# A change to a kernel

A Trainium2 kernel in raw Bass. Each change is traced through the code before it is run; then its result is given, and at the end why.

## The inputs

The reference program's inputs, by name, type and shape:

~~~text
L0_attn_x: float32 [16, 256, 128]
L0_attn_w_norm: float32 [128]
L0_attn_W_in: float32 [128, 384]
L0_attn_lambda_log: float32 [128]
L0_attn_W_out: float32 [128, 128]
L0_ffn_weight: float32 [128, 128]
L0_ffn_disha: float32 [64, 128]
L1_attn_time_mix_k: float32 [128]
L1_attn_time_mix_v: float32 [128]
L1_attn_time_mix_r: float32 [128]
L1_attn_time_decay: float32 [128]
L1_attn_time_first: float32 [128]
L1_attn_Wk: float32 [128, 128]
L1_attn_Wv: float32 [128, 128]
L1_attn_Wr: float32 [128, 128]
L1_attn_Wo: float32 [128, 128]
L1_attn_ln_w: float32 [128]
L1_attn_ln_b: float32 [128]
L1_ffn_ln1_w: float32 [128]
L1_ffn_ln1_b: float32 [128]
L1_ffn_ln2_w: float32 [128]
L1_ffn_ln2_b: float32 [128]
L1_ffn_conv_w: float32 [128, 1, 3]
L1_ffn_attn_w: float32 [128, 384]
L1_ffn_proj_w: float32 [128, 128]
L1_ffn_router_w: float32 [128, 4]
L1_ffn_expert_wv: float32 [4, 128, 1024]
L1_ffn_expert_proj: float32 [4, 512, 128]
~~~

## The kernel

This version passes the check below. Parts that the changes do not touch are left out, as marked.

~~~python
from contextlib import ExitStack
import concourse.bass as bass
from concourse import mybir
F32 = mybir.dt.float32
BF16 = mybir.dt.bfloat16
I32 = mybir.dt.int32
U32 = mybir.dt.uint32
ALU = mybir.AluOpType
ACT = mybir.ActivationFunctionType
AX_X = mybir.AxisListType.X
ds = bass.ds
P = 128
B, T, C = 16, 256, 128
TOK = B * T
NT = TOK // P
CH = 512
NCH = TOK // CH
TPC = CH // P
SPC = CH // T
H, D = 16, 8
E, FF = 4, 512
FB = FF // P
GROUPS_G = 2
GT = NT // GROUPS_G
GB = GT + E - 1
NB = GROUPS_G * GB
LN_EPS, RMS_EPS = 1e-5, 1e-6
SCALE = float(D) ** -0.5
Q_PART = (0, 0, 0, 1, 1, 2)
K_PART = (0, 1, 2, 0, 1, 0)
MAX_ROW = 96
LANES = 4
PARAMS = ["w_norm", "lambda_log", "mix_k", "mix_v", "mix_r", "decay", "first", "ln_w", "ln_b",
          "ln1_w", "ln1_b", "ln2_w", "ln2_b", "conv0", "conv1", "conv2"]
GROUPS = ((0, 0, 4), (0, 4, 4), (1, 0, 8), (0, 8, 4), (0, 12, 4), (1, 8, 8))
NG = len(GROUPS)
NS = 12
class Signal:
    def __init__(self, sem, per=1):
        self.sem, self.per = sem, per
    def start(self, eng):
        eng.sem_inc(self.sem, 2 * self.per)
    def done(self, c, n=None):
        return (c + 2) * self.per + (self.per if n is None else n)
    def freed(self, c):
        return (c + 1) * self.per
class Fixed:
    def __init__(self, sem):
        self.sem = sem
class Lanes:
    def __init__(self, sems, per):
        self.sems, self.per = sems, per
    def start(self, eng):
        for s in self.sems:
            eng.sem_inc(s, self.per)
    def wait_done(self, eng, u, turn):
        eng.wait_ge(self.sems[u], (turn + 2) * self.per)
    def wait_freed(self, eng, u, turn):
        eng.wait_ge(self.sems[u], (turn + 1) * self.per)
def run_steps(eng, n, step, lag, period=2, peel=1):
    lo = max((lag + period - 1) // period, peel) * period
    hi = lo + (n - lo) // period * period
    def fixed(s):
        step(s, lambda l: (s - l, (s - l) % period, (s - l) // period), lambda l: 0 <= s - l < n)
    for s in range(lo):
        fixed(s)
    if hi > lo:
        with eng.Fori(0, (hi - lo) // period) as i:
            for w in range(lo, lo + period):
                step(i * period + w,
                     lambda l: (i * period + (w - l), (w - l) % period, i + (w - l) // period),
                     lambda l: True)
    for s in range(hi, n + lag):
        fixed(s)
START = {k: [n * NCH + (n > 0) + c for c in range(NCH)] for n, k in enumerate("ABCD")}
START["F"] = [c // 4 * 7 + c % 4 for c in range(NCH)]
START["G"] = [c // 4 * 7 + 6 + c % 4 // 2 for c in range(NCH)]
def dense(parts):
    steps = {}
    for n, (stage, lag, part) in enumerate(parts):
        for c in range(NCH):
            steps.setdefault(START[stage][c] + lag, []).append((n, c, part))
    for s in sorted(steps):
        for _, c, part in sorted(steps[s], key=lambda a: a[:2]):
            part(c, c % 2, c // 2)
def in_turn(eng, n, parts, period=2, peel=1):
    def step(s, at, live):
        for lag, part in parts:
            if live(lag):
                part(*at(lag))
    run_steps(eng, n, step, max(lag for lag, _ in parts), period, peel)
def model_kernel(nc, x_in, params_in, w_in, w_out, w_ffn, disha2, w_kvr, w_o, w_qk, w_v, w_proj,
                 w_router, w_up, w_down, ident_in, rope_in, mask_in, pick_in, before_in, block_in, code_in, out):
    x_tiles = x_in.rearrange("(n p) c -> p n c", p=P)
    qk_dram = nc.dram_tensor("qk_parts", [2, 3, P, TOK], BF16, kind="Internal").ap()
    sorted_in, sorted_res = ([nc.dram_tensor(f"{name}{g}", [GB * P, w], F32, kind="Internal").ap()
                              for g in range(GROUPS_G)] for name, w in (("sorted_in", C), ("sorted_res", C + 1)))
    with ExitStack() as ctx:
        def sb(name, shape, dt=F32):
            return ctx.enter_context(nc.sbuf_tensor(name, shape, dt))
        def sem(name):
            return ctx.enter_context(nc.semaphore(name))
        def signal(name, per=1):
            return Signal(sem(name), per)
        X = sb("X", [P, NT, C])
        XR = sb("XR", [P, NT, C + 1])
        XRES = XR[:, :, 0:C]
        codes = sb("codes", [P, NT])
        Y = sb("Y", [P, NT, C])
        V = sb("V", [P, NT, C])
        XA = V
# ... lines 112 to 121 left out
        DISHA = sb("DISHA", [P, C])
# ... lines 123 to 138 left out
        ones = sb("ones", [P, T])
        xs = sb("xs", [P, 2, TPC, C])
        xT = sb("xT", [P, 2, CH])
        ta, tr, gv, ga, rv, uu, y = (sb(k, [P, 2, CH]) for k in ("ta", "tr", "gv", "ga", "rv", "uu", "y"))
# ... lines 143 to 151 left out
        QS = stack_q[:].bitcast(BF16).rearrange("p (l h t) -> p l h t", l=LANES, h=H)
# ... lines 153 to 155 left out
        KS = stack_k[:].bitcast(BF16).rearrange("p (l h t) -> p l h t", l=LANES, h=H)
        Vx = sb("Vx", [P, 2, 2, H, 32])
        Pt = mix[:].rearrange("p u n t -> p (u n t)")[:, 0:2048].rearrange("p (u n) -> p u n", u=2)
        M = sb("M", [P, 2, 2, H])
# ... lines 160 to 163 left out
        HN = Y
        used = [0]
        def late(*shape):
            n = 1
            for k in shape:
                n *= k
            a = stack_k[:, used[0]:used[0] + n]
            used[0] += n
            if len(shape) == 1:
                return a
            names = "abc"[:len(shape)]
            return a.rearrange(f"p ({' '.join(names)}) -> p {' '.join(names)}",
                               **{k: v for k, v in zip(names, shape)})
# ... lines 177 to 181 left out
        before = sb("before", [P, P])
        before_b, ones_b = (sb(k, [P, P], BF16) for k in ("before_b", "ones_b"))
# ... lines 184 to 193 left out
        ps = ctx.enter_context(nc.psum_tensor("ps", [P, 8, 512], F32))
        def par(name):
            k = PARAMS.index(name)
            return params[:, k:k + 1]
# ... lines 198 to 205 left out
        N_POOL = 7
        stat_v = sem("stat_v")
        s_xs = signal("s_xs")
        s_new = signal("s_new")
# ... lines 210 to 249 left out
        summed = sem("summed")
        zeroed = sem("zeroed")
        s_turnG, s_xTG, s_rt, s_lg = (signal(k) for k in ("s_turnG", "s_xTG", "s_rt", "s_lg"))
        s_cnt = sem("s_cnt")
        route_v = sem("route_v")
# ... lines 255 to 259 left out
        s_bT, s_hT, s_up, s_silu, s_glu, s_gT, s_gTc, s_dn, s_yc = (
            signal(k) for k in ("s_bT", "s_hT", "s_up", "s_silu", "s_glu", "s_gT", "s_gTc", "s_dn", "s_yc"))
# ... lines 262 to 264 left out
        NEW0 = {k: NCH * n for n, k in enumerate("ABCF")}
        TWICE = "ACD"
        source = {"A": X, "B": X, "C": X, "D": X, "G": XA}
        def out_bank(stage, u):
            return 7 - u if stage in "BF" else 7
        def scaled(stage, c):
            s, n = (s_xsC, c) if stage == "C" else (s_xs, XS0[stage] + c)
            return s.sem, s.done(n)
        FACTORS = {"A": 15, "B": 14, "C": 15, "D": 15, "G": 14}
        factors_c = [2 * (FACTORS["A"] + FACTORS["B"]) + (h + 1) * FACTORS["C"] for h in range(2)]
        ONE_HOT = [6 + g * (17 + E) for g in range(GROUPS_G)]
        ROUTED = [17 + g * (17 + E) for g in range(GROUPS_G)]
        block = ctx.enter_context(nc.Block())
        @block.sync
        def _(sp):
# ... lines 280 to 284 left out
            def store_parts(c, u, turn):
                for n in range(2):
                    sp.wait_ge(s_lo.sem, s_lo.done(c, n + 1))
                    sp.dma_start(qk_dram[n, :, :, ds(c * CH, CH)].rearrange("a p t -> p a t"),
                                 kq[:, u, n, :, :]).then_inc(s_st.sems[u], 16)
# ... lines 290 to 293 left out
            def load_stack(b, u, turn):
                if not isinstance(b, int) or b >= LANES:
                    sp.wait_ge(s_ST.sem, s_ST.done(b - LANES))
                for n, (dst, split) in enumerate(((QS, Q_PART), (KS, K_PART))):
                    for k, part in enumerate(split):
                        sp.dma_start(
                            dst[D * k:D * (k + 1), u, :, :],
                            qk_dram[n, part, :, ds(b * T, T)].rearrange("(h d) t -> d h t", d=D),
                        ).then_inc(s_ldst.sems[u], 16)
            def first_stacks(c, u, turn):
                if c * SPC >= LANES:
                    return
                if c == 0:
                    sp.wait_ge(prep_pool, N_POOL)
                    sp.wait_ge(zeroed, 32 * GROUPS_G)
                s_st.wait_done(sp, u, turn)
                for b in range(c * SPC, (c + 1) * SPC):
                    load_stack(b, b % LANES, b // LANES)
            def other_stacks(b, u, turn):
                if not isinstance(b, int) or b >= LANES:
                    load_stack(b, u, turn)
            def max_rows(b, u, turn):
                sp.wait_ge(s_mp.sem, s_mp.done(b))
                for r in range(2):
                    sp.dma_start(QS[MAX_ROW + r:MAX_ROW + r + 1, u, :, :], mp[:, u, r, :])\
                      .then_inc(s_mrow.sems[u], 16)
# ... lines 320 to 326 left out
            def block_rows(tensors, k):
                return tensors[k // GB][k % GB * P:(k % GB + 1) * P, :]
            for s in range(NB + 2):
                if s < NB:
                    u = s % LANES
                    if s % GB == 0:
                        sp.wait_ge(scattered[s // GB], 16 * GT)
                    sp.wait_ge(s_bT.sem, s_bT.done(s - LANES) if s >= LANES else 2)
                    sp.dma_start(hs[:, u, :], block_rows(sorted_in, s)).then_inc(s_hs.sems[u], 16)
                if s >= 2:
                    k = s - 2
                    if k % GB == 0:
                        sp.wait_ge(scattered_res[k // GB], 16 * GT)
                    sp.wait_ge(s_yc.sem, s_yc.done(k - LANES) if k >= LANES else 2)
                    sp.dma_start(res[:, k % LANES, :], block_rows(sorted_res, k)).then_inc(s_lres.sems[k % LANES], 16)
# ... lines 342 to 344 left out
        def _(pool):
# ... lines 346 to 349 left out
            def fill(n):
                if n:
                    pool.wait_ge(prep_pool, n)
                pool.memset(fills[n][0], fills[n][1]).then_inc(prep_pool, 1)
            fill(0)
            fill(1)
            def fill_stacks(c, u, turn):
                if c + 2 < len(fills):
                    fill(c + 2)
            def gates(c, u, turn):
                pool.wait_ge(s_actA.sem, s_actA.done(c, 5))
                pool.wait_ge(s_uu.sem, s_uu.freed(c))
                pool.tensor_tensor(rv[:, u, :], tr[:, u, :], gv[:, u, :], ALU.mult).then_inc(s_rv.sem, 1)
            def shift(c, u, turn):
                pool.wait_ge(s_xT.sem, s_xT.done(TR0["C"] + c))
                pool.wait_ge(s_mix.sem, s_mix.freed(c))
                pool.tensor_tensor(dif[:, u, :].rearrange("p (s t) -> p s t", s=SPC), hp[:, u, :, 2:T + 2],
                                   hp[:, u, :, 1:T + 1], ALU.subtract).then_inc(s_dif.sem, 1)
            def receive(c, u, turn):
                pool.wait_ge(s_kvC.sem, s_kvC.done(c))
                pool.wait_ge(s_sig.sem, s_sig.done(c))
                pool.wait_ge(s_out.sem, s_out.freed(NEW0["C"] + c))
                pool.tensor_tensor(y[:, u, :], sk[:, u, :], rg[:, u, :], ALU.mult).then_inc(s_yC.sem, 1)
            def rotate(c, u, turn):
                for n in range(2):
                    pool.wait_ge(s_rot.sem, s_rot.done(c, 2 * n + 2))
                    pool.wait_ge(s_rem.sem, s_rem.done(c - 1, n + 1))
                    pool.tensor_tensor(full[:, n, :], rot[:, n, 0, :], rot[:, n, 1, :], ALU.add)\
                        .then_inc(s_full.sem, 1)
            def low_parts(c, u, turn):
                s_st.wait_freed(pool, u, turn)
                for n in range(2):
                    pool.wait_ge(s_hi.sem, s_hi.done(c, n + 3))
                    pool.tensor_tensor(kq[:, u, n, 2, :], rem[:, n, :], kq[:, u, n, 1, :], ALU.subtract)\
                        .then_inc(s_lo.sem, 1)
            def keep(stage):
                def part(c, u, turn):
                    pool.wait_ge(*scaled(stage, c))
                    f = r1 if stage == "D" else rp1
                    for n in range(c * TPC, c * TPC + TPC // 2):
                        ins = pool.tensor_scalar(XRES[:, n, :], X[:, n, :], f[:, n:n + 1], mr[:, n:n + 1],
                                                 ALU.mult, ALU.add)
                    ins.then_inc(s_res.sem, 1)
                return part
            dense([("A", 1, gates), ("A", 0, keep("A")), ("B", 0, fill_stacks), ("C", 1, shift), ("C", 0, keep("C")), ("C", 3, receive),
                   ("D", 3, rotate), ("D", 0, keep("D")), ("D", 3, low_parts)])
            def spread_values(b, u, turn):
                pool.wait_ge(s_pv.sem, s_pv.freed(b))
                for kb in range(2):
                    ins = pool.tensor_copy(
                        Vx[:, u % 2, kb, :, 0:D],
                        V[:, ds(b * 2 + kb, 1), :].rearrange("p o (h d) -> p (o h) d", h=H))
                ins.then_inc(s_vx.sem, 1)
            pool.wait_ge(s_v.sem, s_v.done(NCH - 1))
            in_turn(pool, B, [(0, spread_values)])
            def scatter(rows, to, g, t, done):
                pool.indirect_dma_start(
                    out=to[g], out_offset=bass.IndirectOffsetOnAxis(ap=pos[:, t:t + 1], axis=0),
                    in_=rows[:, t, :], in_offset=None).then_inc(done[g], 16)
            def add_streams(g):
                for c in range(g * GT // TPC, (g + 1) * GT // TPC):
                    pool.wait_ge(s_new.sem, s_new.done(NEW0["F"] + c))
                    t = slice(c * TPC, (c + 1) * TPC)
                    pool.tensor_tensor(XRES[:, t, :], X[:, t, :], XA[:, t, :], ALU.add).then_inc(summed, 1)
                pool.wait_ge(summed, (g + 1) * GT // TPC)
            pool.wait_ge(zeroed, 32 * GROUPS_G)
            pool.wait_ge(route_v, ROUTED[0])
            for t in range(GT):
                scatter(HN, sorted_in, 0, t, scattered)
            add_streams(0)
            for t in range(GT):
                scatter(XR, sorted_res, 0, t, scattered_res)
            pool.wait_ge(route_v, ROUTED[1])
            add_streams(1)
            for k in range(NB):
                if k < GT:
                    scatter(HN, sorted_in, 1, GT + k, scattered)
                    scatter(XR, sorted_res, 1, GT + k, scattered_res)
                pool.wait_ge(s_yc.sem, s_yc.done(k))
                pool.indirect_dma_start(
                    out=out, out_offset=bass.IndirectOffsetOnAxis(ap=row[:, k % LANES:k % LANES + 1], axis=0),
                    in_=yo[:, k % LANES, :], in_offset=None, bounds_check=TOK - 1, oob_is_err=False)\
                    .then_inc(outputs[k % LANES], 16)
        @block.scalar
        def _(act):
            for s in (s_xsC, s_tap, s_res2, s_xT, s_actA, s_sig, s_hi, s_v, s_exp, s_yr, s_xTG, s_lg, s_hT, s_silu, s_gTc):
                s.start(act)
            for n, (dst, src) in enumerate((
                    (params[:], params_in), (W_in[:], w_in), (ident[:], ident_in), (W_out[:], w_out),
                    (W_ffn[:], w_ffn), (DISHA[:], disha2), (W_kvr[:], w_kvr), (W_o[:], w_o),
                    (W_qk[:], w_qk), (W_v[:], w_v), (W_proj[:], w_proj), (W_router[:], w_router),
                    (rope[:], rope_in), (masks[:], mask_in), (pick[:], pick_in),
                    (before[:], before_in), (block_at[:], block_in), (codes[:], code_in))):
                act.dma_start(dst, src).then_inc(ld_w if n < N_W else ld_w2, 16)
            act.wait_ge(ld_w, 16 * N_W)
# ... lines 445 to 447 left out
            def constants(c, u, turn):
                copies = [(masks_b[:, :, k, :], masks[:]) for k in range(4)]
                copies += [(before_b[:], before[:]), (ones_b[:], ones[:, 0:P]), (XR[:, :, C], codes[:])]
                if c == 0:
                    act.wait_ge(ld_w2, 16 * N_W2)
                    act.wait_ge(prep_pool, 1)
                if c < len(copies):
                    nc.scalar.copy(*copies[c]).then_inc(prep_act, 1)
            def copy_turned(stage, users):
                def part(c, u, turn):
                    act.wait_ge(s_tr.sem, s_tr.done(TR0[stage] + c))
                    for sig, value in users:
                        act.wait_ge(sig.sem, value(c))
                    nc.scalar.copy(xT[:, u, :], ps[:, 0, :]).then_inc(s_xT.sem, 1)
                return part
            def scale_turned(stage, dst, w, b, users):
                def part(c, u, turn):
                    act.wait_ge(s_tr.sem, s_tr.done(TR0[stage] + c))
                    for sig, value in users:
                        act.wait_ge(sig.sem, value(c))
                    src, to = ps[:, 0, :], dst[:, u]
                    if dst is hp:
                        src, to = src.rearrange("p (s t) -> p s t", s=SPC), hp[:, u, :, 2:T + 2]
                    nc.scalar.activation(to, src, ACT.Identity, bias=par(b), scale=par(w)).then_inc(s_xT.sem, 1)
                return part
            def act_a(c, u, turn):
                act.wait_ge(s_y.sem, s_y.freed(c))
                for n, (dst, fn, scale) in enumerate(((ta, ACT.Tanh, 0.5), (tr, ACT.Tanh, 0.5), (gv, ACT.Gelu, 1.0))):
                    act.wait_ge(s_mmA.sem, s_mmA.done(c, n + 1))
                    nc.scalar.activation(dst[:, u, :], ps[:, 1 + 3 * u + n, :], fn, scale=scale).then_inc(s_actA.sem, 1)
                for dst, src in ((ga, ta), (tr, tr)):
                    act.wait_ge(s_actA.sem, s_actA.done(c, 2))
                    nc.scalar.activation(dst[:, u, :], src[:, u, :], ACT.Copy, bias=0.5, scale=0.5)\
                        .then_inc(s_actA.sem, 1)
            out_b = lambda c: s_out.freed(NEW0["B"] + c)
            def scale_c(c, u, turn):
                act.wait_ge(stat_v, factors_c[c // (NCH // 2)])
                act.wait_ge(s_xs.sem, s_xs.done(XS0["B"] + NCH - 1))
                act.wait_ge(s_tr.sem, s_tr.freed(TR0["C"] + c))
                for j in range(TPC):
                    n = c * TPC + j
                    ins = nc.scalar.activation(xs[:, u, j, :], X[:, n, :], ACT.Identity, bias=ms[:, n:n + 1],
                                               scale=rs[:, n:n + 1])
                ins.then_inc(s_xsC.sem, 1)
            def act_c(c, u, turn):
                act.wait_ge(s_mmC.sem, s_mmC.done(c, 3))
                act.wait_ge(s_yC.sem, s_yC.freed(c))
                nc.scalar.activation(rg[:, u, :], ps[:, 1 + 3 * u + 2, :], ACT.Sigmoid).then_inc(s_sig.sem, 1)
            pads = [(Fixed(prep_pool), lambda c: 2)]
            def first_tap(c, u, turn):
                act.wait_ge(s_xT.sem, s_xT.done(TR0["D"] + c))
                act.wait_ge(s_mmD.sem, s_mmD.freed(c))
                nc.scalar.activation(hc[:, u, :].rearrange("p (s t) -> p s t", s=SPC), hp[:, u, :, 2:T + 2],
                                     ACT.Copy, scale=par("conv2")).then_inc(s_tap.sem, 1)
            def split(c, u, turn):
                s_st.wait_freed(act, u, turn)
                for n in range(2):
                    act.wait_ge(s_full.sem, s_full.done(c, n + 1))
                    nc.scalar.copy(kq[:, u, n, 0, :], full[:, n, :]).then_inc(s_hi.sem, 1)
                for n in range(2):
                    act.wait_ge(s_rem.sem, s_rem.done(c, n + 1))
                    nc.scalar.copy(kq[:, u, n, 1, :], rem[:, n, :]).then_inc(s_hi.sem, 1)
            def keep(stage):
                def part(c, u, turn):
                    act.wait_ge(*scaled(stage, c))
                    f = r1 if stage == "D" else rp1
                    for n in range(c * TPC + TPC // 2, (c + 1) * TPC):
                        ins = nc.scalar.activation(XRES[:, n, :], X[:, n, :], ACT.Identity, bias=mr[:, n:n + 1],
                                                   scale=f[:, n:n + 1])
                    ins.then_inc(s_res2.sem, 1)
                return part
            def copy_values(c, u, turn):
                act.wait_ge(s_mmD.sem, s_mmD.done(c, 5))
                nc.scalar.copy(V[:, ds(c * TPC, TPC), :], ps[:, 5, :].rearrange("p (t c) -> p t c", t=TPC))\
                    .then_inc(s_v.sem, 1)
# ... lines 523 to 548 left out
            def scale_g(c, u, turn):
                act.wait_ge(s_turnG.sem, s_turnG.done(c))
                act.wait_ge(s_rt.sem, s_rt.freed(c))
                nc.scalar.activation(xTg[:, u, :], ps[:, 1 + 2 * u, :], ACT.Identity, bias=par("ln2_b"),
                                     scale=par("ln2_w")).then_inc(s_xTG.sem, 1)
            def take_logits(c, u, turn):
                act.wait_ge(s_rt.sem, s_rt.done(c))
                nc.scalar.copy(logits[:, c * TPC:(c + 1) * TPC, :],
                               ps[:, 2, 0:TPC * E].rearrange("p (t e) -> p t e", t=TPC)).then_inc(s_lg.sem, 1)
            dense([("G", 1, take_logits), ("F", 0, copy_turned("F", [(s_out, out_f)])), ("G", 0, scale_g)])
            def block_in_(k, u, turn):
                act.wait_ge(s_bT.sem, s_bT.done(k))
                act.wait_ge(s_up.sem, s_up.freed(k))
                nc.scalar.activation(hT[:, u, :], ps[:, 0, 0:P], ACT.Identity, bias=par("ln2_b"),
                                     scale=par("ln2_w")).then_inc(s_hT.sem, 1)
            def block_silu(k, u, turn):
                act.wait_ge(s_up.sem, s_up.done(k))
                act.wait_ge(s_glu.sem, s_glu.freed(k))
                nc.scalar.activation(sg[:, u, :], ps[:, 1 + u, :], ACT.Silu).then_inc(s_silu.sem, 1)
            def block_turned(k, u, turn):
                act.wait_ge(s_gT.sem, s_gT.done(k))
                act.wait_ge(s_dn.sem, s_dn.freed(k))
                nc.scalar.copy(gT[:, u, :], ps[:, 5, :]).then_inc(s_gTc.sem, 1)
            in_turn(act, NB, [(3, block_turned), (1, block_silu), (0, block_in_)])
        @block.vector
        def _(dve):
# ... lines 575 to 577 left out
            def tiles(c, j):
                return ds(c * TPC + j, 1)
            def take_stats(src, c):
                for j in range(TPC):
                    dve.bn_stats(bn[:, tiles(c, j), :].rearrange("p o s -> p (o s)"),
                                 src[:, tiles(c, j), :].rearrange("p o c -> p (o c)"))
            links = [0]
            def link(*made):
                links[0] += 1
                made[-1].then_inc(stat_v, 1)
                dve.wait_ge(stat_v, links[0])
# ... lines 589 to 620 left out
            def scale_inputs(stage):
                f = rs if stage in TWICE else r1
                def part(c, u, turn):
                    if stage != "G":
                        dve.wait_ge(s_tr.sem, s_tr.freed(TR0[stage] + c))
                    for j in range(TPC):
                        x = source[stage][:, tiles(c, j), :].rearrange("p o c -> p (o c)")
                        to = HN[:, c * TPC + j, :] if stage == "G" else xs[:, u, j, :]
                        ins = dve.tensor_scalar(to, x, mean[:, tiles(c, j)],
                                                f[:, tiles(c, j)], ALU.subtract, ALU.mult)
                    ins.then_inc(s_xs.sem, 1)
                return part
            def add_product(stage):
                k0 = NEW0[stage]
                to = XA if stage == "F" else X
                def part(c, u, turn):
                    dve.wait_ge(s_out.sem, s_out.done(k0 + c))
                    kept = X if stage == "B" else XRES
                    if stage != "B":
                        dve.wait_ge(s_res.sem, s_res.done(RES0[stage] + c))
                        dve.wait_ge(s_res2.sem, s_res2.done(RES0[stage] + c))
                    dve.tensor_tensor(to[:, ds(c * TPC, TPC), :], ps[:, out_bank(stage, u), :].rearrange("p (t c) -> p t c", t=TPC),
                                      kept[:, ds(c * TPC, TPC), :], ALU.add).then_inc(s_new.sem, 1)
                    dve.drain()
                    take_stats(to, c)
                    if (c + 1) % (NCH // 2) == 0:
                        factors({"A": "B", "B": "C", "C": "D", "F": "G"}[stage], c // (NCH // 2))
                return part
            def take_inputs(c):
                dve.wait_ge(ld_x[c], 16)
                take_stats(X, c)
                if (c + 1) % (NCH // 2) == 0:
                    factors("A", c // (NCH // 2))
            def second_half(c, u, turn):
                if c < NCH // 2:
                    take_inputs(c + NCH // 2)
# ... lines 657 to 661 left out
            dve.tensor_scalar(W_in[:], W_in[:], par("w_norm"), None, ALU.mult).then_inc(prep, 1)
            dve.tensor_scalar(lam[:, 1:2], lam[:, 0:1], -0.5, -0.5, ALU.mult, ALU.add).then_inc(prep, 1)
            dve.tensor_scalar(dec[:, 1:2], dec[:, 0:1], 0.5, 0.5, ALU.mult, ALU.add).then_inc(prep, 1)
            dve.wait_ge(prep, 3)
            dve.tensor_scalar(W_out[:], W_out[:], lam[:, 1:2], None, ALU.mult).then_inc(prep, 1)
            dve.tensor_scalar(decay_row[:], ones[:], dec[:, 1:2], None, ALU.mult).then_inc(prep, 1)
            dve.tensor_tensor(W_ffn[:], W_ffn[:], DISHA[:], ALU.add).then_inc(prep, 1)
            dve.tensor_copy(ident_b[:], ident[:]).then_inc(prep, 1)
            def recur(c, u, turn):
                dve.wait_ge(s_rv.sem, s_rv.done(c))
                dve.wait_ge(s_y.sem, s_y.freed(c))
                dve.scalar_tensor_tensor(out=uu[:, u, :], in0=ga[:, u, :], scalar=-1.0, in1=rv[:, u, :],
                                         op0=ALU.add, op1=ALU.mult).then_inc(s_uu.sem, 1)
                dve.wait_ge(s_uu.sem, s_uu.done(c))
                dve.wait_ge(s_out.sem, s_out.freed(NEW0["A"] + c))
                for s in range(SPC):
                    t = slice(s * T, (s + 1) * T)
                    ins = dve.tensor_tensor_scan(y[:, u, t], ga[:, u, t], uu[:, u, t], 0.0, ALU.mult, ALU.add)
                ins.then_inc(s_y.sem, 1)
            def mixes(c, u, turn):
                dve.wait_ge(s_dif.sem, s_dif.done(c))
                dve.wait_ge(s_mmC.sem, s_mmC.freed(c))
                for n, name in enumerate(("mix_k", "mix_v", "mix_r")):
                    dve.scalar_tensor_tensor(
                        out=mix[:, u, n, :].rearrange("p (s t) -> p s t", s=SPC),
                        in0=dif[:, u, :].rearrange("p (s t) -> p s t", s=SPC), scalar=par(name),
                        in1=hp[:, u, :, 1:T + 1], op0=ALU.mult, op1=ALU.add).then_inc(s_mix.sem, 1)
            def states(c, u, turn):
                K, Vb = ps[:, 1 + 3 * u, :], ps[:, 2 + 3 * u, :]
# ... lines 691 to 697 left out
                dve.scalar_tensor_tensor(out=sk[:, u, :], in0=sk[:, u, :], scalar=first[:], in1=K,
                                         op0=ALU.mult, op1=ALU.add).then_inc(s_kvC.sem, 1)
                dve.wait_ge(s_kvC.sem, s_kvC.done(c, 2))
                dve.tensor_tensor(sk[:, u, :], sk[:, u, :], Vb, ALU.mult).then_inc(s_kvC.sem, 1)
            def convolve(c, u, turn):
                dve.wait_ge(s_tap.sem, s_tap.done(c))
                o = hc[:, u, :].rearrange("p (s t) -> p s t", s=SPC)
                for k, name in ((1, "conv1"), (0, "conv0")):
                    if k == 0:
                        dve.wait_ge(s_conv.sem, s_conv.done(c, 1))
                    dve.scalar_tensor_tensor(out=o, in0=hp[:, u, :, k:k + T], scalar=par(name), in1=o,
                                             op0=ALU.mult, op1=ALU.add).then_inc(s_conv.sem, 1)
            def rotations(c, u, turn):
                for n in range(2):
                    for k in range(2):
                        dve.wait_ge(s_mmD.sem, s_mmD.done(c, 2 * n + k + 1))
                        dve.wait_ge(s_full.sem, s_full.done(c, n - 1))
                        dve.tensor_tensor(
                            rot[:, n, k, :].rearrange("p (s t) -> p s t", s=SPC),
                            ps[:, 1 + 2 * n + k, :].rearrange("p (s t) -> p s t", s=SPC),
                            rope[:, k:k + 1, :].to_broadcast([P, SPC, T]), ALU.mult).then_inc(s_rot.sem, 1)
            def remainder(n):
                def part(c, u, turn):
                    dve.wait_ge(s_hi.sem, s_hi.done(c, n + 1))
                    dve.wait_ge(s_lo.sem, s_lo.done(c - 1, n + 1))
                    dve.tensor_tensor(rem[:, n, :], full[:, n, :], kq[:, u, n, 0, :], ALU.subtract)\
                        .then_inc(s_rem.sem, 1)
                return part
# ... lines 726 to 730 left out
            def maximum(b, u, n):
                dve.wait_ge(s_S.sem, s_S.done(b, n + 1))
                if n == 0:
                    dve.wait_ge(s_mT.sem, s_mT.freed(b))
                if n < 4:
                    to, src = M[:, u, 0, 4 * n:4 * n + 4], ps[:, n % 2, :].rearrange("p (h k) -> p h k", h=4)
                else:
                    h = 2 * (n - 4)
                    to, src = M[:, u, 1, h:h + 2], ps[:, n % 2, :].rearrange("p (h k) -> p h k", h=2)
                dve.tensor_reduce(to, src, AX_X, ALU.max).then_inc(s_max.sem, 1)
# ... lines 741 to 753 left out
            def minus_max(b, u, turn):
                dve.wait_ge(s_mT.sem, s_mT.done(b))
                s_mrow.wait_freed(dve, u, turn)
                dve.tensor_scalar(mp[:, u, 0, :], ps[0:H, 7, 0:T], -1.0, None, ALU.mult).then_inc(s_mp.sem, 1)
                dve.wait_ge(s_mp.sem, s_mp.done(b, 1))
                dve.scalar_tensor_tensor(out=mp[:, u, 1, :], in0=ps[0:H, 7, 0:T], scalar=-1.0,
                                         in1=mp[:, u, 0, :], op0=ALU.mult, op1=ALU.subtract)\
                    .then_inc(s_mp.sem, 1)
            def attend(s, at, live):
                for n in range(NS):
                    if live(0):
                        b, u, _ = at(0)
                        maximum(b, u % 2, n)
                    if n == 1 and live(1):
                        minus_max(*at(1))
                    if n == 5 and live(3):
                        normalise(at(3)[0], 1)
                    if n == 9 and live(2):
                        normalise(at(2)[0], 0)
            run_steps(dve, B, attend, 3, LANES)
            def route(c, u, turn):
                if (c + 1) % (NCH // GROUPS_G):
                    return
                g = c // (NCH // GROUPS_G)
                t = slice(g * GT, (g + 1) * GT)
                k = slice(g * GB, (g + 1) * GB)
                wide = lambda a: a.rearrange("p (t e) -> p t e", e=1).to_broadcast([P, GT, E])
                over = lambda a: a.rearrange("p (t e) -> p t e", t=1).to_broadcast([P, GT, E])
                def link(*made):
                    routes[0] += 1
                    made[-1].then_inc(route_v, 1)
                    dve.wait_ge(route_v, routes[0])
                dve.wait_ge(s_lg.sem, s_lg.done(c))
                link(dve.tensor_reduce(lmax[:, t], logits[:, t, :], AX_X, ALU.max))
                link(dve.tensor_tensor(pk[:, t, :], logits[:, t, :], wide(lmax[:, t]), ALU.is_equal))
                link(dve.tensor_tensor(pk[:, t, :], pk[:, t, :], over(pick[:]), ALU.mult))
                link(dve.tensor_reduce(smax[:, t], pk[:, t, :], AX_X, ALU.max))
                link(dve.tensor_tensor(oh[:, t, :], pk[:, t, :], wide(smax[:, t]), ALU.is_equal))
                link(dve.tensor_copy(oh_b[:, t, :], oh[:, t, :]))
                assert routes[0] == ONE_HOT[g]
                dve.wait_ge(s_cnt, g + 1)
                tile_n = ps[:, 5, 0:GT * E].rearrange("p (t e) -> p t e", t=GT)
                link(*(dve.tensor_tensor_scan(cum[:, e, :], ones[:, 0:GT], tile_n[:, :, e], 0.0, ALU.mult, ALU.add)
                       for e in range(E)))
                link(dve.tensor_scalar(padded_i, cum[:, :, GT - 1], float(P - 1), None, ALU.add))
                shift = P.bit_length() - 1
                link(dve.tensor_scalar(padded_i, padded_i, shift, shift, ALU.logical_shift_right,
                                       ALU.logical_shift_left))
                link(dve.tensor_copy(padded, padded_i))
                link(dve.tensor_tensor_scan(ends, ones[:, 0:E], padded, 0.0, ALU.mult, ALU.add))
                link(dve.tensor_tensor(starts, ends, padded, ALU.subtract),
                     dve.tensor_tensor(at4[:, t, :], cum[:].rearrange("p e t -> p t e"), tile_n, ALU.subtract))
                link(dve.tensor_tensor(at4[:, t, :], at4[:, t, :],
                                       ps[:, 4, 0:GT * E].rearrange("p (t e) -> p t e", t=GT), ALU.add))
                link(dve.tensor_tensor(at4[:, t, :], at4[:, t, :], over(starts), ALU.add))
                link(dve.tensor_tensor(at4[:, t, :], at4[:, t, :], oh[:, t, :], ALU.mult))
                link(dve.tensor_reduce(posf[:, t], at4[:, t, :], AX_X, ALU.add))
                link(dve.tensor_copy(pos[:, t], posf[:, t]))
                assert routes[0] == ROUTED[g]
                link(dve.tensor_scalar(expf[:, k], block_at[:], starts[:, 1:2], None, ALU.is_ge))
                for e in range(2, E):
                    link(dve.scalar_tensor_tensor(out=expf[:, k], in0=block_at[:], scalar=starts[:, e:e + 1],
                                                  in1=expf[:, k], op0=ALU.is_ge, op1=ALU.add))
                link(dve.tensor_scalar(exp_i[:, k], expf[:, k], float(FF), None, ALU.mult))
            routes = [0]
            dense([("G", 1, route), ("F", 2, add_product("F")), ("G", -1, scale_inputs("G"))])
            def block_glu(k, u, turn):
                dve.wait_ge(s_silu.sem, s_silu.done(k))
                dve.wait_ge(s_gT.sem, s_gT.freed(k))
                dve.tensor_tensor(glu[:, u % 2, :], sg[:, u % 2, :], ps[:, 3 + u % 2, :], ALU.mult)\
                    .then_inc(s_glu.sem, 1)
            def block_out(k, u, turn):
                s_lres.wait_done(dve, u, turn)
                if not isinstance(k, int) or k >= LANES:
                    dve.wait_ge(outputs[u], 16 * turn)
                dve.tensor_scalar(row[:, u:u + 1], res[:, u, C:C + 1], -1.0, float(TOK), ALU.mult, ALU.add)
                dve.wait_ge(s_dn.sem, s_dn.done(k))
                dve.tensor_tensor(yo[:, u, :], res[:, u, 0:C], ps[:, 6 + u % 2, 0:C], ALU.add).then_inc(s_yc.sem, 1)
            in_turn(dve, NB, [(1, block_glu), (3, block_out)], LANES, peel=2)
        @block.tensor
        def _(pe):
# ... lines 835 to 837 left out
            def turn(stage):
                def part(c, u, turn_):
                    pe.wait_ge(s_xT.sem, s_xT.done(TR0[stage] + c - 1))
                    if stage == "F":
                        pe.wait_ge(s_yn.sem, s_yn.done(B - 1))
                    else:
                        pe.wait_ge(*scaled(stage, c))
                    for j in range(TPC):
                        src = Y[:, c * TPC + j, :] if stage == "F" else xs[:, u, j, :]
                        ins = pe.transpose(ps[:, 0, j * P:(j + 1) * P], src, ident[:])
                    ins.then_inc(s_tr.sem, 1)
                return part
            def product(stage, a, w, ready):
                k0 = NEW0[stage]
                def part(c, u, turn_):
                    ready(c)
                    pe.wait_ge(s_new.sem, s_new.freed(k0 + c) if stage in "BF" and c > 0 else s_new.done(k0 + c - 1))
                    for j in range(TPC):
                        ins = pe.matmul(ps[:, out_bank(stage, u), j * C:(j + 1) * C], a[:, u, j * P:(j + 1) * P], w[:],
                                        start=(j == 0), stop=True, skip_group_check=True)
                    ins.then_inc(s_out.sem, 1)
                return part
            pe.wait_ge(ld_w, 16 * N_W)
            pe.wait_ge(prep, 7)
            def project_a(c, u, turn_):
                pe.wait_ge(s_xT.sem, s_xT.done(TR0["A"] + c))
                pe.wait_ge(s_actA.sem, s_actA.freed(c))
                for n in range(3):
                    pe.matmul(ps[:, 1 + 3 * u + n, :], W_in[:, n * C:(n + 1) * C], xT[:, u, :],
                              start=True, stop=True).then_inc(s_mmA.sem, 1)
            def project_c(c, u, turn_):
                pe.wait_ge(s_kvC.sem, s_kvC.freed(c))
                pe.wait_ge(s_sig.sem, s_sig.freed(c))
                if c == 1:
                    pe.wait_ge(s_new.sem, s_new.done(NEW0["B"] + NCH - 1))
                for n in range(3):
                    pe.wait_ge(s_mix.sem, s_mix.done(c, n + 1))
                    pe.matmul(ps[:, 1 + 3 * u + n, :], W_kvr[:, n * C:(n + 1) * C], mix[:, u, n, :],
                              start=True, stop=True).then_inc(s_mmC.sem, 1)
            def project_d(c, u, turn_):
                pe.wait_ge(s_conv.sem, s_conv.done(c))
                if c == 0:
                    pe.wait_ge(s_kvC.sem, s_kvC.done(NCH - 1))
                for n in range(4):
                    pe.wait_ge(s_rot.sem, s_rot.done(c - 1, n + 1))
                    pe.matmul(ps[:, 1 + n, :], W_qk[:, n * C:(n + 1) * C], hc[:, u, :],
                              start=True, stop=True).then_inc(s_mmD.sem, 1)
                pe.wait_ge(s_v.sem, s_v.done(c - 1))
                for j in range(TPC):
                    ins = pe.matmul(ps[:, 5, j * C:(j + 1) * C], hc[:, u, j * P:(j + 1) * P], W_v[:],
                                    start=(j == 0), stop=True, skip_group_check=True)
                ins.then_inc(s_mmD.sem, 1)
            def weights_there(c, u, turn_):
                if c == 0:
                    pe.wait_ge(ld_w2, 16 * N_W2)
# ... lines 893 to 920 left out
            def turned_scores(b, lane, g):
                kb, h0, nh = GROUPS[g]
                pe.wait_ge(s_exp.sem, s_exp.done(b, g - 1))
                for half in range(2):
# ... lines 925 to 932 left out
                    for k in range(nh // 2):
                        h = h0 + half * nh // 2 + k
                        ins = pe.matmul(bank[:, k * w:(k + 1) * w], KS[:, lane, h, kb * P:(kb + 1) * P],
                                        QS[:, lane, h, kb * P:T], start=False, stop=True, skip_group_check=True)
                ins.then_inc(s_ST.sem, 1)
            def weigh(b, u, g):
# ... lines 939 to 943 left out
                for k in range(nh):
                    h = h0 + k
                    j, q = h % 4, h // 4 % 2
                    ins = pe.matmul(ps[32 * j:32 * j + 32, 6, q * T + kb * P:(q + 1) * T], Vx[:, u, kb, h, :],
                                    Pt[:, g % 2, k * w:(k + 1) * w], start=(g % 3 == 0), stop=(kb == 1),
                                    skip_group_check=True)
                ins.then_inc(s_pv.sem, 1)
            def turn_outputs(b, half):
                pe.wait_ge(s_yn.sem, s_yn.done(b, half))
                pe.wait_ge(s_yr.sem, s_yr.done(b, half + 1))
                for k in range(4):
                    ins = pe.transpose(ps[:, 7, k * P:(k + 1) * P], yr[:, half, k * P:(k + 1) * P], ident[:])
                ins.then_inc(s_yT.sem, 1)
            def turn_maxima(b, u):
                pe.wait_ge(s_max.sem, s_max.done(b))
                for q in range(2):
                    ins = pe.transpose(ps[0:H, 7, q * P:(q + 1) * P], M[:, u, q, :], ident[:])
                ins.then_inc(s_mT.sem, 1)
            def attend(s, at, live):
# ... lines 963 to 969 left out
                for g in range(NG):
# ... lines 971 to 974 left out
                    if live(0):
                        scores(b0, lane0, 2 * g + 1)
                    if live(2) and g > 0:
                        weigh(b2, lane2 % 2, g - 1)
                    if g == 0 and live(1):
                        if live(3):
                            pe.wait_ge(s_yn.sem, s_yn.done(at(3)[0], 1))
                        turn_maxima(at(1)[0], at(1)[1] % 2)
                    if g == 2 and live(3):
                        pe.wait_ge(s_mp.sem, s_mp.done(at(1)[0] if live(1) else B - 1))
                        turn_outputs(at(3)[0], 1)
                    if g == 4 and live(2):
                        pe.wait_ge(s_mp.sem, s_mp.done(at(1)[0] if live(1) else B - 1))
                        turn_outputs(b2, 0)
# ... lines 989 to 991 left out
            def turn_g(c, u, turn_):
                pe.wait_ge(s_xTG.sem, s_xTG.freed(c))
                pe.wait_ge(s_xs.sem, s_xs.done(XS0["G"] + c))
                for j in range(TPC):
                    ins = pe.transpose(ps[:, 1 + 2 * u, j * P:(j + 1) * P], HN[:, c * TPC + j, :], ident[:])
                ins.then_inc(s_turnG.sem, 1)
            def logits_g(c, u, turn_):
                pe.wait_ge(s_xTG.sem, s_xTG.done(c))
                pe.wait_ge(s_lg.sem, s_lg.done(c - 1))
                for j in range(TPC):
                    ins = pe.matmul(ps[:, 2, j * E:(j + 1) * E], xTg[:, u, j * P:(j + 1) * P], W_router[:],
                                    start=(j == 0), stop=True, skip_group_check=True)
                ins.then_inc(s_rt.sem, 1)
            def count_g(c, u, turn_):
                if (c + 1) % (NCH // GROUPS_G):
                    return
                g = c // (NCH // GROUPS_G)
                pe.wait_ge(route_v, ONE_HOT[g])
                o = oh_b[:, g * GT:(g + 1) * GT, :].rearrange("p t e -> p (t e)")
                pe.matmul(ps[:, 4, 0:GT * E], before_b[:], o, start=True, stop=True)
                pe.matmul(ps[:, 5, 0:GT * E], ones_b[:], o, start=True, stop=True).then_inc(s_cnt, 1)
            dense([("G", 1, logits_g),
                   ("F", 1, product("F", xT, W_proj, lambda c: pe.wait_ge(s_xT.sem, s_xT.done(TR0["F"] + c)))),
                   ("F", 0, turn("F")), ("G", 1, count_g), ("G", 0, turn_g)])
            pe.wait_ge(ld_e, 32)
            pe.wait_ge(route_v, ROUTED[-1] + E)
            def block_turn(k, u, turn_):
                s_hs.wait_done(pe, u, turn_)
                pe.wait_ge(s_hT.sem, s_hT.done(k - 1))
                pe.transpose(ps[:, 0, 0:P], hs[:, u, :], ident[:]).then_inc(s_bT.sem, 1)
            def block_up(k, u, turn_, e):
                pe.wait_ge(s_hT.sem, s_hT.done(k))
                pe.wait_ge(s_glu.sem, s_glu.freed(k))
                for n in range(2):
                    ins = pe.matmul(ps[:, 1 + 2 * n + u % 2, :], hT[:, u % 2, :], W_up[:, ds(e * 2 + n * FF, FF)],
                                    start=True, stop=True)
                ins.then_inc(s_up.sem, 1)
            def block_back(k, u, turn_):
                pe.wait_ge(s_glu.sem, s_glu.done(k))
                pe.wait_ge(s_gTc.sem, s_gTc.done(k - 1))
                for f in range(FB):
                    ins = pe.transpose(ps[:, 5, f * P:(f + 1) * P], glu[:, u % 2, f * P:(f + 1) * P], ident[:])
                ins.then_inc(s_gT.sem, 1)
            def block_down(k, u, turn_, e):
                pe.wait_ge(s_gTc.sem, s_gTc.done(k))
                pe.wait_ge(s_yc.sem, s_yc.freed(k))
                for f in range(FB):
                    ins = pe.matmul(ps[:, 6 + u % 2, 0:C], gT[:, u % 2, f * P:(f + 1) * P],
                                    W_down[:, ds(e + f * C, C)], start=(f == 0), stop=(f == FB - 1))
                ins.then_inc(s_dn.sem, 1)
            def blocks(s, at, live):
                def expert(l):
                    return pe.value_load(exp_i[0:1, ds(at(l)[0], 1)], min_val=0, max_val=(E - 1) * FF)
                if live(3):
                    block_back(*at(3))
                if live(1):
                    block_up(*at(1), expert(1))
                if live(3):
                    block_down(*at(3), expert(3))
                if live(0):
                    block_turn(*at(0))
            run_steps(pe, NB, blocks, 3, LANES)
_OUTS = [((B, T, C), "float32")]
def kernel(**inputs):
    import numpy as np
    import concourse.bacc as bacc
    from concourse.bass_utils import run_bass_kernel_spmd as run
    g = {k: np.asarray(v) for k, v in inputs.items()}
    L1 = "L1_attn_"
    F = "L1_ffn_"
    turned = np.arange(C).reshape(H, 2, D // 2)[:, ::-1].reshape(-1)
    wq, wk, wv = (g[F + "attn_w"][:, k * C:(k + 1) * C] for k in range(3))
# ... lines 1064 to 1071 left out
    rope = np.stack([np.tile(np.cos(angle), (H, 1)), np.tile(np.sin(angle) * sign, (H, 1))], 1).astype(np.float32)
    q, k = np.arange(P)[:, None], np.arange(P)[None, :]
    before = (q < k).astype(np.float32)
    mask = np.stack([np.where(k > q, -1e30, 0.0), np.where(q > k, -1e30, 0.0)], 1).astype(np.float32)
    arrays = {
# ... lines 1077 to 1085 left out
        "pick": np.tile(np.arange(E, 0, -1, dtype=np.float32), (P, 1)),
        "before": before, "block": np.tile(np.arange(GB, dtype=np.float32) * P, (P, 1)),
# ... lines 1088 to 1091 left out
    for name, a in arrays.items():
        a = np.ascontiguousarray(a)
        data[f"in_{name}"] = a
        args.append(nc.dram_tensor(f"in_{name}", a.shape, mybir.dt.from_np(a.dtype), kind="ExternalInput").ap())
    o = nc.dram_tensor("out_0", [TOK, C], F32, kind="ExternalOutput").ap()
# ... lines 1097 to 1100 left out
~~~

## The check

Each version is built for the chip and then run in the instruction-level simulator with its race detector on. The run must end, and the outputs must be finite and agree with the reference within bounds. A version can fail by a data race, a semaphore race, a deadlock, NaN or inf, wrong values, a read of memory that it has not written, or a refusal by the build. The simulator fills memory that was never written with NaN and refuses most reads of bytes that still belong to an earlier tile.

## Change 1, to the kernel above

~~~diff
--- before.py
+++ after.py
@@ -73,8 +73,8 @@
     for s in range(hi, n + lag):
         fixed(s)
 START = {k: [n * NCH + (n > 0) + c for c in range(NCH)] for n, k in enumerate("ABCD")}
-START["F"] = [c // 4 * 7 + c % 4 for c in range(NCH)]
-START["G"] = [c // 4 * 7 + 6 + c % 4 // 2 for c in range(NCH)]
+START["F"] = list(range(NCH))
+START["G"] = [c // 4 * 4 + 6 + c % 4 // 2 for c in range(NCH)]
 def dense(parts):
     steps = {}
     for n, (stage, lag, part) in enumerate(parts):
@@ -406,23 +406,24 @@
                 pool.indirect_dma_start(
                     out=to[g], out_offset=bass.IndirectOffsetOnAxis(ap=pos[:, t:t + 1], axis=0),
                     in_=rows[:, t, :], in_offset=None).then_inc(done[g], 16)
-            def add_streams(g):
-                for c in range(g * GT // TPC, (g + 1) * GT // TPC):
-                    pool.wait_ge(s_new.sem, s_new.done(NEW0["F"] + c))
-                    t = slice(c * TPC, (c + 1) * TPC)
-                    pool.tensor_tensor(XRES[:, t, :], X[:, t, :], XA[:, t, :], ALU.add).then_inc(summed, 1)
-                pool.wait_ge(summed, (g + 1) * GT // TPC)
+            def add_streams(c):
+                pool.wait_ge(s_new.sem, s_new.done(NEW0["F"] + c))
+                t = slice(c * TPC, (c + 1) * TPC)
+                pool.tensor_tensor(XRES[:, t, :], X[:, t, :], XA[:, t, :], ALU.add).then_inc(summed, 1)
+                pool.wait_ge(summed, c + 1)
             pool.wait_ge(zeroed, 32 * GROUPS_G)
+            for c in range(GT // TPC):
+                add_streams(c)
             pool.wait_ge(route_v, ROUTED[0])
             for t in range(GT):
                 scatter(HN, sorted_in, 0, t, scattered)
-            add_streams(0)
             for t in range(GT):
                 scatter(XR, sorted_res, 0, t, scattered_res)
             pool.wait_ge(route_v, ROUTED[1])
-            add_streams(1)
             for k in range(NB):
                 if k < GT:
+                    if k % TPC == 0:
+                        add_streams((GT + k) // TPC)
                     scatter(HN, sorted_in, 1, GT + k, scattered)
                     scatter(XR, sorted_res, 1, GT + k, scattered_res)
                 pool.wait_ge(s_yc.sem, s_yc.done(k))
@@ -1014,7 +1015,7 @@
                    ("F", 1, product("F", xT, W_proj, lambda c: pe.wait_ge(s_xT.sem, s_xT.done(TR0["F"] + c)))),
                    ("F", 0, turn("F")), ("G", 1, count_g), ("G", 0, turn_g)])
             pe.wait_ge(ld_e, 32)
-            pe.wait_ge(route_v, ROUTED[-1] + E)
+            pe.wait_ge(route_v, ROUTED[0] + E)
             def block_turn(k, u, turn_):
                 s_hs.wait_done(pe, u, turn_)
                 pe.wait_ge(s_hT.sem, s_hT.done(k - 1))
@@ -1042,6 +1043,8 @@
             def blocks(s, at, live):
                 def expert(l):
                     return pe.value_load(exp_i[0:1, ds(at(l)[0], 1)], min_val=0, max_val=(E - 1) * FF)
+                if isinstance(s, int) and s == 3:
+                    pe.wait_ge(route_v, ROUTED[-1] + E)
                 if live(3):
                     block_back(*at(3))
                 if live(1):
~~~

### Trace

**Step 1. Hunks.**
- `START["F"]` becomes 0..7. `START["G"]` becomes 6,6,7,7,10,10,11,11 (before: F = 0,1,2,3,7,8,9,10 and G = 6,6,7,7,13,13,14,14). This reorders `dense` on PE, ACT and DVE: PSUM banks 0, 1, 2, 3, 4, 5, 6, 7 and semaphores, among them `s_tr`, `s_xT`, `s_out`, `s_new`, `s_xs`, `s_xTG`, `s_rt`, `s_lg`, `s_cnt`.
- `add_streams` now takes a chunk. Chunks 0..3 run before `route_v >= ROUTED[0]`, and chunks 4..7 inside the block loop. It touches XRES, X, XA and `summed`.
- The PE wait before the blocks drops from `ROUTED[-1] + E` to `ROUTED[0] + E`.
- A PE wait for `ROUTED[-1] + E` is added at s == 3 of `blocks`.

**Step 2. New issue orders.** `dense` sorts by step, then part index, then c.
- PE: step 5 prodF4, turnF5. Step 6 prodF5, turnF6, turnG0, turnG1. Step 7 logits0, logits1, prodF6, turnF7, turnG2, turnG3. Step 8 logits2, logits3, prodF7, count(3). Step 10 turnG4, 5. Step 11 logits4, 5, turnG6, 7. Step 12 logits6, 7, count(7).
- ACT: step 6 copyF6, scaleG0, scaleG1. Step 7 take0, take1, copyF7, scaleG2, 3. Step 8 take2, 3. Steps 10 to 12 handle the rest.
- DVE: step 5 addF3, scaleG0, 1. Step 6 addF4, scaleG2, 3. Step 7 addF5. Step 8 route(3), addF6. Step 9 addF7, scaleG4, 5. Step 10 scaleG6, 7. Step 12 route(7).

**Step 3. Does the new order deadlock?** The riskiest place is DVE step 8, where route(3) stands before addF6. It waits for `s_lg.done(3)` and `s_cnt >= 1`. PE must pass prodF7 before count(3). prodF7 waits for `s_new.freed(k0+7)`, which equals `done(k0+5)`, that is addF5, issued on DVE at step 7. prodF6 needs addF4 and prodF5 needs addF3, both issued earlier. count(3) waits for `route_v >= 6`, which DVE reaches from `s_lg` alone. On ACT, scaleG2 waits for `s_rt.done(0)`, and logits0 stands first in PE step 7. logits1 waits for `s_lg.done(0)`, and take0 is the first ACT part of step 7. turnG4 waits for scaleG4, at DVE step 9 after addF7, whose product is PE step 8. No cycle shows in the printed waits. `out_f` is defined in left-out lines and is not guessed at.

**Step 4. Bank overlap between F and G.** F uses bank 0 for transposes and banks 7 and 6 for products. G uses 1 and 3 for transposes, 2 for logits, 4 and 5 for counts. These are disjoint. Bank 1 is reused by turnG2 behind `s_xTG.freed(2)`, equal to done(0), after ACT's read. Bank 2 is reused behind `s_lg.done(c - 1)`.

**Step 5. HN = Y.** scaleG0 writes Y tiles 0..3 at DVE step 5. turnF0 read them, and addF0 waited for `s_out`, which follows `s_xT` and `s_tr` of chunk 0. scaleG4 comes after addF7 in the same way. Covered.

**Step 6. `add_streams`.** With per = 1 it waits for `s_new.done(NEW0["F"] + c)`, after DVE's read of XRES and write of XA for chunk c, so the overwrite of XRES follows its reader. `summed` reaches 4 before the group 0 scatters of XR. In the loop k = 0, 4, 8, 12 gives chunks 4, 5, 6, 7 and waits 5..8. Tiles 16 + k..16 + k + 3 are exactly those scattered next. All addF complete by DVE step 9, which needs no pool block work. The `wait_ge(summed, c + 1)` covers the cross-reader, the scatter DMA.

**Step 7. Expert indices.** `exp_i[0:1, k]` for k = 0, 1 is in group 0 (columns 0..18). The links after ROUTED[0] are 1 + (E - 2) + 1 = 4 = E, so `route_v >= 21` covers those columns. The first group 1 index is k = 19, after the s == 3 wait.

**Step 8. What else did the old PE wait protect?** It held all block work until `route_v >= 42`, that is, after every DVE read in route(7). The new wait of 21 is already met when PE leaves `dense`, since count(7) waited for ONE_HOT[1] = 6 + 21 = 27. So PE enters `blocks` right after
`pe.matmul(ps[:, 4, 0:GT * E], before_b[:], o, ...)` and the bank 5 matmul of count(7).
DVE then reads bank 5 (`tile_n`), in the scan and in the `starts` link, and later
`ps[:, 4, 0:GT * E].rearrange(...)`.

Blocks by hand (lag 3, period 4, so s = 0..3 are fixed steps):
- s = 0: block_turn(0), bank 0.
- s = 1: block_up(0), u % 2 = 0, banks 1 and 3; block_turn(1).
- s = 2: block_up(1), u % 2 = 1, banks `1 + 2 * n + 1` = 2 and 4; block_turn(2).
- s = 3: the new wait for 42, then block_back(0), bank 5.

Bank 5 is guarded by the new wait. Bank 4 is written at s = 2, one step before it.

**Step 9. Does another wait order block_up(1) behind DVE's bank 4 read?** Its waits are `s_hT.done(1)` and `s_glu.freed(1)`. The second is value 2, which is the initial credit of a `Signal` (`start` adds 2), with no glu needed. `s_hT` comes from ACT block_in_(1), which waits for `s_bT.done(1)` and `s_up.freed(1)`. Before it ACT issues block_silu(0), waiting for `s_up.done(0)` and `s_glu.freed(0)`; neither involves DVE's routing. block_turn(1) waits for `s_hs`. SP loads hs after `scattered[0] >= 256`, and pool's group 0 scatters wait only for `route_v >= 17`. The `route_v >= 38` wait on pool stands after them. The value_load for k = 1 needs only group 0. So no path leads from DVE's route(7) read of bank 4 to the matmul.

The matmul writes all 512 columns of bank 4 with `start=True`, so columns 0..63, the group 1 prefix counts, are overwritten. The Trainium skill's PSUM page says TensorE writing a bank and quadrant while VectorE reads it is a collision, and asks for a semaphore guard by bank. Even without simultaneous access, a late DVE read takes up-projection values as counts.

**Step 10. Bank 2 at s = 2.** ACT's last take_logits read it; block_in_(1) follows on ACT's strict FIFO queue and its `s_hT` is waited for by PE. That one is ordered, unlike bank 4.

**Step 11. Weighing.** The reordering, the split sums, the expert indices and bank 5 all close. Bank 4 remains open: DVE's group 1 read against PE's block_up(1) write. The slow group 0 scatters may often delay the write past the read, so values could come out right, but that delay is timing and no wait. The race detector is expected to report this unordered pair; wrong positions would be a consequence only on a bad schedule.

Verdict before the run: it fails with a data race (chance of passing: 8 in 100).

### Result

The version failed with a data race.

~~~text
PsumBankConflict: PSUM bank conflict (core 0): PE WRITE(ps) and the earlier DVE READ(ps) both use PSUM bank 4, partitions 0-31, and nothing orders them: the earlier instruction is DVE instruction #1027 and engine PE is only synchronized with DVE instructions through #1016.
Prior Instruction I-3911 : DVE TensorTensor wait:S[route_v]>=33 out=[dt.float32@stack_k_set+2248:[[8192, 128], [1, 64]]] in=[dt.float32@stack_k_set+2248:[[8192, 128], [1, 64]], dt.float32@ps_set+2048:[[4096, 128], [1, 64]]] op=AluOpType.add  update:S[route_v]++1
Current Instruction I-6478 :  PE Matmult out=[dt.float32@ps_set+2048:[[4096, 128], [1, 512]]] in=[dt.float32@stack_q_set:R[PE_tmp_6476][[8192, 128], [1, 512]], dt.float32@stack_k_set+640:[[8192, 128], [1, 128]]] start_tensor_calc=True stop_tensor_calc=True tile_size=(128, 128) tile_position=(0, 0)  update:S[s_up]++1
~~~

## Trying a fix

Steps 8 and 9 found it. DVE instruction #1027, waiting for `route_v` >= 33, reads bank 4 as group 1's prefix counts; I-6478 is `block_up(1)` at s == 2. PE's 42 wait at s == 3 comes one step late. It must precede this write, and bank 5's.

~~~diff
--- before.py
+++ after.py
@@ -1044,5 +1044,5 @@
                 def expert(l):
                     return pe.value_load(exp_i[0:1, ds(at(l)[0], 1)], min_val=0, max_val=(E - 1) * FF)
-                if isinstance(s, int) and s == 3:
+                if isinstance(s, int) and s == 2:
                     pe.wait_ge(route_v, ROUTED[-1] + E)
                 if live(3):
~~~

The wait for 42 now stands before `block_up(1)`, so the bank 4 read, whose link makes 34, and the earlier bank 5 read are both complete. Steps 0 and 1 use only banks 0, 1 and 3 and still overlap the group 1 routing. `route(7)` needs logits and counts that PE issued before the blocks, so no deadlock follows. The remaining risk is a second fault in left-out lines or in the reordered streams. Chance of passing: 90 in 100.

The patched version passed the check.

The run confirms that the wait for 42 at `s == 2` closes the bank 4 pair without a deadlock in the simulator; the patched version was not run on a chip. The patch cures the fault. It gives up the overlap of s = 2 with the end of `route(7)`. The cause's "It must precede this write" is too strong for 42: by the printed code a wait for 34 there would do for bank 4, with 42 left at s == 3; that version was not run.

## Why change 1 failed

The rule is PSUM ownership by bank and quadrant, from the Trainium skill's PSUM page. Before the change, `pe.wait_ge(route_v, ROUTED[-1] + E)` stood ahead of the blocks and kept all their PSUM writes behind the last read in `route(7)`.

A chip could be harmed (not run): if the accesses overlap, the skill's page gives a `PSUM_COLLISION` with wrong read data, and a late read takes overwritten counts.

The trace in hindsight. The cause was reached. Steps 8 and 9 decided it and their conclusions hold: the first by running s = 0..3 by hand, the second by finding no other path to the write. Step 9's remark that pool's group 0 scatters wait only for `route_v >= 17` is too narrow: ahead of them also stand the wait for `zeroed` and the `s_new` and `summed` waits of `add_streams` for chunks 0..3. None of these waits for `route(7)`, so the pair stays open. Recounted: ROUTED[1] = 38, ONE_HOT[1] = 27, 38 + 4 = 42, and the read's wait of 33 agrees.

The result settles that the pair is unordered. Step 3 left `out_f` open because its lines are not printed; the patched version, which keeps the new order, ended in the simulator. Step 11's remark that slow scatters may often delay the write is a guess about timing.

To carry over. When a wait before a loop is lowered and its old value is restored some trips inside, list every PSUM bank and quadrant the earlier trips write and find, for each, the last access by another engine that the old wait covered. Each such access must still be ordered before the write to that bank and quadrant, by the new wait or by another path.
